# A change to a kernel

A Trainium2 kernel in raw Bass. Each change is traced through the code before it is run; then its result is given, and at the end why.

## The inputs

From the reference program:

~~~python
kernel_name = 'mk_xattn_ffn_d1_seqx_r2_272f84'
~~~

The reference program's inputs, by name, type and shape:

~~~text
x: float32 [2, 1024, 2048]
ctx_4096: float32 [2, 2048, 2048]
L0_xattn_x1_scale: float32 [1]
L0_xattn_x1_zp: float32 [1]
L0_xattn_x2_scale: float32 [1]
L0_xattn_x2_zp: float32 [1]
L0_ffn_W_base: float32 [2048, 2048]
L0_ffn_b_base: float32 [2048]
L0_ffn_W_router: float32 [8, 2048]
L0_ffn_lora_A: float32 [8, 16, 2048]
L0_ffn_lora_B: float32 [8, 2048, 16]
~~~

## The kernel

This version passes the check below. Parts that the changes do not touch are left out, as marked.

~~~python
import concourse.bass as bass
from concourse import mybir
from contextlib import ExitStack
FP32 = mybir.dt.float32
FP16 = mybir.dt.float16
I32 = mybir.dt.int32
U16 = mybir.dt.uint16
U8 = mybir.dt.uint8
ALU = mybir.AluOpType
ACT = mybir.ActivationFunctionType
AX = mybir.AxisListType
P = 128
BATCH = 2
TOKENS = 1024
D = 2048
KT = D // P
JT = D // P
CH = 512
NC = TOKENS // CH
W3 = 342
NCH = 3
QW = NCH * W3
PAIR = 2 * P
FOURS = [(0, PAIR, 2), (PAIR, PAIR, 4), (2 * PAIR, PAIR, 6), (3 * PAIR, QW - 3 * PAIR, 8)]
THREES = [(0, W3, 3), (W3, W3, 6), (2 * W3, W3, 8)]
def pieces(n):
    return FOURS if n < 3 else THREES
def last(n):
    return len(pieces(n)) - 1
RING = 4
NQ = 3
TT = TOKENS // P
E, R = 8, 16
AR = E * R + E
AR1 = AR + 1
EPS = 1e-5
ROUND = 1.5 * 2.0 ** 23
SQRT_D = 46.0
SCALING = 2.0
HALF = KT // 2
PAIRS = KT // 2
STEPS = BATCH * JT
GROUPS = [[0, 1, 2]] + [[n] for n in range(3, JT)] + [[JT, JT + 1]] + [[n] for n in range(JT + 2, STEPS)]
ORDER = [(0, 0), (1, 0), (0, 1), (1, 1), (2, 0), (2, 1)] + [(n, c) for c in (2, 3) for n in range(3)]
ORDER += [(n, c) for g in GROUPS[1:] for c in range(NCH) for n in g]
POS = {nc_: i for i, nc_ in enumerate(ORDER)}
ROWS = BATCH * TT
LN_GROUPS = [(0, 1), (1, 1), (2, 1), (3, 2), (5, 2), (7, 1), (8, 2), (10, 2), (12, 2), (14, 2)]
LN_OF = {t0 + m: (g, m) for g, (t0, w) in enumerate(LN_GROUPS) for m in range(w)}
STATS_AT = {3: 11, 6: 12, 7: 13, 9: 14, 11: 15}
SCALE_AT = {4: 7, 8: 8, 12: 9}
STD_AT = {3: 7, 7: 8, 11: 9}
BYTES_AT = {3: 10, 5: 11, 7: 12, 9: 13, 11: 14, 13: 15}
POOL_ROWS = [2, 4, 6, 9]
POOL_AT = {0: 2, 1: 4, 2: 6, 4: 9}
LOAD_AT = {3: 11, 6: 12, 8: 13, 10: 14, 12: 15}
FOLD_AT = {JT: (0,), JT + 2: (1, 2), JT + 3: (3,), JT + 4: (4,), JT + 5: (5,), JT + 6: (6,), JT + 7: (7,)}
ON_ACT = [0, 1] + list(range(4, STEPS, 2))
ON_DVE = [n for n in range(STEPS) if n not in ON_ACT]
EXPONENT = 0x7F800000
UNITS = JT // 2
PRODUCTS = 7
HOLES = 4
W_SLOTS = 10
PLAIN = NC * JT
DIFF_AT = [2, 3, 4, 6, 7, 8, 10, 11]
FIRST_MADE = {12: (0, 1), 13: (2, 3), 14: (4,), 15: (5, 6)}
MADE = [(0, 0, 1), (1, 1, 1), (4, 2, 4), (2, 2, 4), (3, 0, 4), (5, 1, 1), (6, 3, 4)]
SUMS = (2, 3, 4, 5)
MADE_AT = {p: k for k, (p, _, _) in enumerate(MADE)}
QUARTERS = [(0, 0), (1, 1), (0, 1), (1, 0)]
TAKES = 7
QUARTER_AT = [0, 3, 5, 6]
FREED = [0, 1, 2, 3, 5, 6, 7]
def xattn_ffn(nc, x, xT, ctx, s1, z1, s2, z2, w_t, w_n, bias, ar, b_t, outT):
    es = ExitStack()
    with es:
        base = (nc.sbuf_base + 31) // 32 * 32
        at = {"top": base}
        def take(name, nbytes):
            at[name] = at["top"]
            at["top"] += (nbytes + 31) // 32 * 32
            return at[name]
        def place(name, shape, dtype, offset):
            return nc.alloc_sbuf_tensor_at(name, shape, dtype, offset=offset)
        def small(name, shape, dtype=FP32):
            n = 1
            for d in shape[1:]:
                n *= d
            return place(name, shape, dtype, take(name, n * (2 if dtype == FP16 else 4)))
        XB = [take(f"xb{b}", JT * 2 * TOKENS * 2) for b in range(BATCH)]
        Q = take("q", KT * QW * 2)
        C = take("c", 2 * KT * P * 4)
        CR = take("cr", NQ * KT * P * 2)
        CU = take("cu", KT * P)
        ACC = take("acc", TOKENS * 4)
        XT = take("xt", 3 * TOKENS * 4)
        x2p = [place(f"x2p{b}", [P, JT, 2, TOKENS], FP16, XB[b]) for b in range(BATCH)]
        q1T = [place("q1T0", [P, KT, QW], FP16, XB[1]), place("q1T1", [P, KT, QW], FP16, Q)]
        ROW_AT = [XB[0], XB[1] + KT * QW * 2]
        ROW_SLOTS = [7, 2]
        rows = [[place(f"rows{b}_{s}", [P, D], FP32, ROW_AT[b] + s * D * 4) for s in range(ROW_SLOTS[b])] for b in range(BATCH)]
        q1u = [[place(f"q1u{b}_{s}", [P, D], U8, ROW_AT[b] + ROW_SLOTS[b] * D * 4 + s * D) for s in range(2)] for b in range(BATCH)]
        q1w = [[place(f"q1w{b}_{s}", [P, D // 2], FP16, ROW_AT[b] + ROW_SLOTS[b] * D * 4 + s * D) for s in range(2)] for b in range(BATCH)]
        folded = place("folded", [P, HALF, TOKENS], FP16, ROW_AT[1])
        ar_f = place("ar_f", [P, KT, AR], FP32, ROW_AT[1] + 2 * D * 4 + 2 * D)
        q1t = [place(f"q1t{s}", [P, PAIRS, P], U16, ROW_AT[1] + 2 * D * 4 + 2 * D + s * D) for s in range(2)]
        ctx_f = [place(f"ctx_f{s}", [P, KT * P], FP32, C + s * KT * P * 4) for s in range(2)]
        ctx_u = [place("ctx_u0", [P, KT * P], U8, CU), place("ctx_u1", [P, KT * P], U8, XB[1] + JT * 2 * TOKENS * 2 - KT * P)]
        ctx_q = [place(f"ctx_q{s}", [P, KT, P], FP16, CR + s * KT * P * 2) for s in range(NQ)]
        xt = [place(f"xt{s}", [P, TOKENS], FP32, XT + s * TOKENS * 4) for s in range(3)]
        acc = place("acc", [P, TOKENS], FP32, ACC)
        ar_p = [small(f"ar_p{s}", [P, KT, AR1], FP16) for s in range(2)]
        w_p = [[place(f"w_p{s}_{h}", [P, KT, P], FP16, Q + (2 * s + h) * KT * P * 2) for h in range(2)] for s in range(2)]
        w_f = [place(f"w_f{s}", [P, HALF, P], FP32, Q + 4 * KT * P * 2 + s * HALF * P * 4) for s in range(2)]
        w_r = [place("w_r0", [P, D // 2], FP32, Q + 4 * KT * P * 2 + 2 * HALF * P * 4), place("w_r1", [P, D // 2], FP32, at["ar_p0"])]
        gt = place("gt", [P, TT, E, E], FP32, C)
        eq = place("eq", [P, TT, E, E], FP32, C + CH * 4)
        h_wide = place("h_wide", [P, P], FP32, C + CH * 4)
        cent = place("cent", [P, TT, E, R], FP32, C + 2 * CH * 4)
        natT = place("natT", [3 * TT, BATCH, P], FP32, C + 4 * CH * 4)
        logit = place("logit", [P, TT, E], FP32, C + 4 * CH * 4 + BATCH * P * 4)
        rank = place("rank", [P, TT, E], FP32, C + 4 * CH * 4 + BATCH * P * 4 + TT * E * 4)
        ex = place("ex", [P, TT, E], FP32, C + 4 * CH * 4 + BATCH * P * 4 + 2 * TT * E * 4)
        xd = [place(f"xd{s}", [P, TOKENS], FP32, C + s * TOKENS * 4) for s in range(2)]
        xd_p = [place(f"xd_p{s}", [P, 2, TOKENS], FP16, C + (2 + s) * TOKENS * 4) for s in range(2)]
        w_q = [place(f"w_q{s}", [P, 2, CH], FP32, C + s * 2 * CH * 4) for s in range(4)]
        rstdB = place("rstdB", [P, TOKENS], FP32, CR)
        meanB = place("meanB", [P, TOKENS], FP32, CR + TOKENS * 4)
        shiftB = place("shiftB", [P, TOKENS], FP32, CR + 2 * TOKENS * 4)
        HW_AT = [CU, XT]
        hwT = [[place(f"hwT{b}_{h}", [P, TOKENS], FP16, HW_AT[b] + h * TOKENS * 2) for h in range(2)] for b in range(BATCH)]
        TAIL = CU + 2 * TOKENS * 2
        b_f = [place(f"b_f{s}", [P, P], FP32, TAIL + s * P * 4) for s in range(2)]
        b_p = [[place(f"b_p{s}_{h}", [P, P], FP16, TAIL + 2 * P * 4 + (2 * s + h) * P * 2) for h in range(2)] for s in range(2)]
        U_AT = [Q + 7 * CH * 8, Q + 7 * CH * 8 + CH * 4, XT + 2 * CH * 4, XT + 3 * CH * 4]
        u = [place(f"u{s}", [P, CH], FP32, U_AT[s]) for s in range(4)]
        sq = [place(f"sq{s}", [P, CH], FP32, XT + (4 + s) * CH * 4) for s in range(2)]
        SLOT_AT = [Q + n * CH * 8 for n in (6, 4, 5, 0, 1, 2)]
        w_slot = [place(f"w_slot{s}", [P, 2, 2, CH], FP16, SLOT_AT[s]) for s in range(W_SLOTS - HOLES)]
        p1c = place("p1c", [P, CH], FP32, Q + 3 * CH * 8)
        u2 = place("u2", [P, CH], FP32, Q + 3 * CH * 8 + CH * 4)
        u3 = place("u3", [P, CH], FP32, CU)
        ct = place("ct", [P, CH], FP32, CU + CH * 4)
        ident16 = small("ident16", [P, P], FP16)
        identF = small("identF", [P, P])
        ones16 = small("ones16", [P, P], FP16)
        onesF = small("onesF", [P, 1])
        stats = [small(f"stats{s}", [P, 4, 6]) for s in range(2)]
        mv = [small(f"mv{s}", [P, 2, 2]) for s in range(2)]
        mean1 = small("mean1", [P, BATCH * TT])
        std1 = small("std1", [P, BATCH * TT])
        lnt = [small(f"lnt{s}", [P, 7, 2]) for s in range(2)]
        eps = small("eps", [P, 1])
        par = small("par", [P, 24])
        asum = small("asum", [P, AR])
        nat = small("nat", [P, 2, BATCH * TT])
        nv = small("nv", [P, BATCH, 8, TT])
        bnd = small("bnd", [P, TT])
        red = small("red", [P, 4])
        spread = small("spread", [P, 2 * P])
        colt = small("colt", [P, 2])
        lower = small("lower", [P, E, E])
        tile1 = small("tile1", [P, 2, TT])
        bias_s = small("bias_s", [P, JT])
        wst = small("wst", [P, 2, 2, 4])
        w_max = small("w_max", [P, 2])
        w_exp = small("w_exp", [P, 2, 2])
        wsc = small("wsc", [P, JT, 2, 2])
        wsum = small("wsum", [P, JT])
        lsc = small("lsc", [P, 4])
        lsc2 = small("lsc2", [P, 2, 2])
        usc = small("usc", [P, 2, 5])
        xsT = small("xsT", [P, 1])
        h_max = small("h_max", [P, 2])
        h_exp = small("h_exp", [P, 2])
        hsc = small("hsc", [P, BATCH, 2])
        assert at["top"] <= nc.sbuf_usable_end, (at["top"], nc.sbuf_usable_end)
        def pc(i):
            return par[:, i:i + 1]
        S1, Z1, S2, Z2 = pc(0), pc(1), pc(2), pc(3)
        IS1, IS2, C1, C2, D1, D2 = pc(4), pc(5), pc(6), pc(7), pc(8), pc(9)
        RC1, RC2, LO1, HI1, LO2, HI2 = pc(10), pc(11), pc(12), pc(13), pc(14), pc(15)
        S12, ND1S, ND2S, DDS, YB = pc(16), pc(17), pc(18), pc(19), pc(20)
        T0, T1, T2 = pc(21), pc(22), pc(23)
        xs = small("xs", [P, 2, 2])
        asc = small("asc", [P, 2])
        assert at["top"] <= nc.sbuf_usable_end, (at["top"], nc.sbuf_usable_end)
        pair = [es.enter_context(nc.psum_tensor(f"pair{i}", [P, 2 * CH], FP32)) for i in range(4)]
        bank = [pair[i // 2][:, (i % 2) * CH:(i % 2 + 1) * CH] for i in range(8)]
        scratch = nc.dram_tensor("scratch", [8, P], FP32, kind="Internal").ap()
        x_kept = nc.dram_tensor("x_kept", [JT, P, TOKENS], FP32, kind="Internal").ap()
        xd_kept = nc.dram_tensor("xd_kept", [JT, P, 2, TOKENS], FP16, kind="Internal").ap()
        nat_rows = nc.dram_tensor("nat_rows", [BATCH, 3, TOKENS], FP32, kind="Internal").ap()
        def sem(name):
            return es.enter_context(nc.semaphore(name))
        par_landed = sem("par_landed")
        par_wide = sem("par_wide")
        par_turned = sem("par_turned")
        par_copied = sem("par_copied")
        par_step = sem("par_step")
        half_landed = sem("half_landed")
        const_ready = sem("const_ready")
        ones_set = sem("ones_set")
        rows_landed = [[sem(f"rows_landed{b}_{s}") for s in range(ROW_SLOTS[b])] for b in range(BATCH)]
        ln_stat = sem("ln_stat")
        ln_newton = sem("ln_newton")
        ln_var = sem("ln_var")
        ln_std = sem("ln_std")
        ln_scale = sem("ln_scale")
        q1_bytes = sem("q1_bytes")
        q1_bytes_pool = sem("q1_bytes_pool")
        q1_turned = sem("q1_turned")
        q1_moved = [sem(f"q1_moved{s}") for s in range(2)]
        q1T_copied = sem("q1T_copied")
        q1T_copied1 = sem("q1T_copied1")
        bound_step = sem("bound_step")
        bound_wide = sem("bound_wide")
        bound_turned = sem("bound_turned")
        xscale_ready = sem("xscale_ready")
        ctx_landed = [sem(f"ctx_landed{s}") for s in range(2)]
        ctx_bytes = sem("ctx_bytes")
        ctx_ready_act = sem("ctx_ready_act")
        ctx_ready_dve = sem("ctx_ready_dve")
        col_ready = sem("col_ready")
        col_added = sem("col_added")
        xt_landed = [sem(f"xt_landed{s}") for s in range(3)]
        x_stored = [sem(f"x_stored{s}") for s in range(3)]
        y_ready = sem("y_ready")
        y_taken = sem("y_taken")
        hi_done = sem("hi_done")
        sq_done = sem("sq_done")
        lo_done = sem("lo_done")
        acc_done = sem("acc_done")
        stat_ready = sem("stat_ready")
        fold_step = sem("fold_step")
        fold_ready = sem("fold_ready")
        ar_landed = sem("ar_landed")
        ar_max = sem("ar_max")
        ar_scaled = sem("ar_scaled")
        ar_hi = sem("ar_hi")
        ar_lo = sem("ar_lo")
        ar_summed = sem("ar_summed")
        asum_ready = sem("asum_ready")
        h_ready = sem("h_ready")
        nat_step = sem("nat_step")
        nat_std = sem("nat_std")
        route_step = sem("route_step")
# ... lines 249 to 307 left out
        MEAN, VE, STD, RS, RSX, MR, SH, NSM = range(8)
        H_BANKS = [[6, 0, 1], [2, 3, 4]]
        def h_tile(b, t):
            return bank[H_BANKS[b][t // 3]][:, (t % 3) * AR1:(t % 3 + 1) * AR1]
        def turned_bank(T):
            return bank[5 if T < TT and T % 2 else 6]
        def nat_bank(b):
            return bank[(7, 0)[b]]
        def h_turned_bank(b, c):
            return bank[(6, 0)[c] if b == 0 else (2, 3)[c]]
        def base_bank(m):
            return bank[(5, 7, 6, 0)[m % 4]]
        def bound_bank(i):
            return bank[(4, 6, 6)[i]][:, 0:P]
        def h_bound_bank(b):
            return bank[(1, 0)[b]][:, 3 * P:4 * P]
        def w_row(j, s):
            return w_r[s if j >= 2 else 0]
        def lora_bank(m):
            return bank[(1, 4)[m % 2]] if m < PLAIN else bank[(1, 4, 0)[(m - PLAIN) % 3]]
        PRODUCT_BANK = [2, 3, 5, 7, 6]
        def product_bank(i, p):
            return bank[PRODUCT_BANK[(PRODUCTS * i + p) % 5]]
        def w_of(i, p, part):
            s = (PRODUCTS * i + p) % W_SLOTS
            if s < HOLES:
                return x2p[1][:, 2 * s:2 * s + 2, part, CH:TOKENS]
            return w_slot[s - HOLES][:, part, :, :]
        first, second = slice(0, CH), slice(CH, TOKENS)
        X_OF = [(x2p[1], 0, first), (x2p[1], HALF, first), (x2p[0], 0, first), (x2p[0], HALF, second),
                (x2p[0], 0, second), (x2p[1], HALF, second), (x2p[0], HALF, first)]
        XD_AT = [2, 3, 4, 6]
        def x_of(p, k, part):
            t, k0, half = X_OF[p]
            return t[:, k0 + k, part, half]
        def out_at(m):
            if m < PLAIN - 4:
                return 0, m // NC, m % NC
            if m < PLAIN:
                return 0, JT - 2 + m % 2, (m - PLAIN + 4) // 2
            i, q = (m - PLAIN) // 4, (m - PLAIN) % 4
            h, c = QUARTERS[q]
            return 1, i + UNITS * h, c
        OUTS = PLAIN + 4 * UNITS
        LAST = [slice(h * CH // 2, (h + 1) * CH // 2) for h in range(2)]
        LAST_BANK = [2, 3]
        def kept(n):
            return len([m for m in range(JT, n + 1) if m % 3 == n % 3])
        def wait_ctx(engine, n):
            if n in ON_ACT:
                engine.wait_ge(ctx_ready_act, ON_ACT.index(n) + 1)
            else:
                engine.wait_ge(ctx_ready_dve, ON_DVE.index(n) + 1)
        def wait_bytes(engine, T):
            if T in POOL_ROWS:
                engine.wait_ge(q1_bytes_pool, POOL_ROWS.index(T) + 1)
            else:
                engine.wait_ge(q1_bytes, T + 1 - len([t for t in POOL_ROWS if t < T]))
        block = es.enter_context(nc.Block())
        @block.sync
        def _(sp):
# ... lines 369 to 378 left out
            def load_ctx(n):
                if n >= 2:
                    sp.wait_ge(ctx_bytes, n - 1)
                sp.dma_start(ctx_f[n % 2][:, :], ctx[n // JT, n % JT, :, :, :].rearrange("p k n -> p (k n)")).then_inc(ctx_landed[n % 2], 16)
            def load_xt(n):
                if n >= 3:
                    sp.wait_ge(sq_done, n - 2)
                    sp.wait_ge(lo_done, n - 2)
                    if n - 3 >= JT:
                        sp.wait_ge(x_stored[n % 3], 16 * kept(n - 3))
                b, j = n // JT, n % JT
                sp.dma_start(xt[n % 3][:, :], xT[j * P:(j + 1) * P, b * TOKENS:(b + 1) * TOKENS]).then_inc(xt_landed[n % 3], 16)
            def turn_rows(T):
                wait_bytes(sp, T)
                if T - TT >= 2:
                    sp.wait_ge(q1T_copied1, T - TT - 1)
                sp.dma_start_transpose(q1t[T % 2][:, :, :], q1u[1][T % 2][:, :].bitcast(U16)).then_inc(q1_moved[T % 2], 16)
# ... lines 396 to 416 left out
            load_rows(TT + 2)
            for n in range(3, STEPS):
                load_xt(n)
                if n + 3 < STEPS:
                    load_ctx(n + 3)
                if n == 3:
# ... lines 423 to 430 left out
            def load_wr(j, s):
                if j >= 2:
                    if j == 2:
                        sp.wait_ge(h_ready, BATCH * TT)
                    sp.wait_ge(w_summed, 2 * j)
                elif 2 * j + s:
                    sp.wait_ge(w_summed, 2 * j + s)
                sp.dma_start(w_row(j, s)[:, :], w_n[j * P:(j + 1) * P, s * (D // 2):(s + 1) * (D // 2)]).then_inc(wr_landed[s], 16)
            def load_wf(j):
                for s in range(2):
                    if j:
                        sp.wait_ge(w_lo, 2 * j - 1 + s)
                    sp.dma_start(w_f[s][:, :, :], w_t[j, :, s * HALF:(s + 1) * HALF, :]).then_inc(wf_landed[s], 16)
            def load_b(j):
                if j >= 2:
                    sp.wait_ge(b_step, 4 * j - 4)
                sp.dma_start(b_f[j % 2][:, :], b_t[:, j * P:(j + 1) * P]).then_inc(b_landed[j % 2], 16)
            def rows_out(b):
                sp.wait_ge(nat_copied, b + 1)
                sp.dma_start(nat_rows[b].rearrange("m (t p) -> (m t) p", p=P), natT[:, b, :]).then_inc(nat_out, 16)
            def rows_in(b, c):
                sp.wait_ge(nat_out, 16 * (b + 1))
                if b:
                    sp.wait_ge(u_ready, PLAIN - 2 + 2 * c)
                t = slice(c * CH, (c + 1) * CH) if b else slice(0, TOKENS)
                for m, dst in enumerate((rstdB, meanB, shiftB)):
                    sp.dma_start(dst[:, t], nat_rows[b, m:m + 1, t].to_broadcast([P, t.stop - t.start])).then_inc(spread_landed[b + c], 16)
            def load_x(m):
                b, j, c = out_at(m)
                sp.wait_ge(stored[m % 4], 16 * (m // 4))
                sp.dma_start(u[m % 4][:, :], x_kept[j, :, c * CH:(c + 1) * CH]).then_inc(xr_landed[m % 4], 16)
            def store(m):
                b, j, c = out_at(m)
                sp.wait_ge(u_ready, m + 1)
                sp.dma_start(outT[j * P:(j + 1) * P, b * TOKENS + c * CH:b * TOKENS + (c + 1) * CH], u[m % 4][:, :]).then_inc(stored[m % 4], 16)
# ... lines 466 to 475 left out
            def store_xd(k):
                sp.wait_ge(xd_lo, 2 * k + 2)
                for s in range(2):
                    sp.dma_start(xd_kept[k + UNITS * s, :, :, :], xd_p[s][:, :, :]).then_inc(xd_stored, 16)
            def xd_load(s):
                k0, half, m = ((0, first, PLAIN - 2), (HALF, second, PLAIN), (0, second, PLAIN), (HALF, first, PLAIN - 2))[s]
                sp.wait_ge(xd_stored, 32 * UNITS)
                sp.wait_ge(g_ready, m)
                sp.wait_ge(u_step, 3 * m)
                for h in range(2):
                    sp.dma_start(x2p[0][:, k0:k0 + HALF, h, half],
                                 xd_kept[k0:k0 + HALF, :, h, half].rearrange("j p t -> p j t")).then_inc(xd_back[s], 16)
# ... lines 488 to 501 left out
            def load_b2(i):
                if i:
                    sp.wait_ge(b2_step, 4 * i)
                else:
                    sp.wait_ge(b_step, 4 * JT)
                for s in range(2):
                    j = i + UNITS * s
                    sp.dma_start(b_f[s][:, :], b_t[:, j * P:(j + 1) * P]).then_inc(b2_landed[s], 16)
# ... lines 510 to 518 left out
            load_wf(1)
            for n in range(STEPS - 3, STEPS):
                sp.wait_ge(x_stored[n % 3], 16 * kept(n))
            sp.wait_ge(lo_done, STEPS)
            sp.wait_ge(acc_done, STEPS)
            rows_out(0)
            rows_in(0, 0)
# ... lines 526 to 596 left out
        def _(act):
            A = nc.scalar
# ... lines 599 to 602 left out
            def ln_std_of(g):
                t0, w = LN_GROUPS[g]
                act.wait_ge(ln_stat, 2 * (t0 + w))
                A.activation(std1[:, t0:t0 + w], mv[g % 2][:, 0:w, 1], ACT.Sqrt, bias=eps[:, :]).then_inc(ln_std, 1)
# ... lines 607 to 617 left out
            def ln_copy(T):
                b, t = T // TT, T % TT
                act.wait_ge(q1_turned, T + 1)
                A.activation(q1T[b][:, :, t * P:(t + 1) * P].rearrange("p (m e) t -> p m e t", e=2),
                             turned_bank(T).bitcast(U8).rearrange("p (m t e) -> p m e t", m=PAIRS, e=2),
                             ACT.Identity, bias=LO1).then_inc(q1T_copied, 1)
            def ctx_act_of(n):
                act.wait_ge(ctx_bytes, n + 1)
                if n >= NQ:
                    act.wait_ge(y_ready, POS[n - NQ, last(n - NQ)] + 1)
                A.activation(ctx_q[n % NQ][:, :, :].rearrange("p k n -> p (k n)"), ctx_u[n % 2][:, :], ACT.Identity, bias=LO2).then_inc(ctx_ready_act, 1)
            def col_add_of(n):
                act.wait_ge(col_ready, n + 1)
                act.wait_ge(y_taken, POS[n, last(n)] + 1)
                A.activation(xt[n % 3][:, :], xt[n % 3][:, :], ACT.Identity, bias=colt[:, n % 2:n % 2 + 1]).then_inc(col_added, 1)
# ... lines 633 to 640 left out
            def sq_of(n):
                if n >= 1:
                    act.wait_ge(acc_done, n)
                A.activation(pair[2][:, :], xt[n % 3][:, :], ACT.Square).then_inc(sq_done, 1)
# ... lines 645 to 667 left out
            ln_bytes_of(TT)
            for n in range(STEPS):
                col_add_of(n)
                if n == JT + 13:
# ... lines 672 to 676 left out
                if n == 0:
                    ctx_act_of(4)
                if n + 3 in ON_ACT and n + 3 > 4:
                    ctx_act_of(n + 3)
                if n in BYTES_AT:
# ... lines 682 to 715 left out
            def xd_high(k):
                act.wait_ge(xd_ready, k + 1)
                if k:
                    act.wait_ge(xd_stored, 32 * k)
                for s in range(2):
                    A.activation(xd_p[s][:, 0, :], xd[s][:, :], ACT.Copy, scale=xsT[:, 0:1]).then_inc(xd_hi, 1)
# ... lines 722 to 739 left out
            def p1_copy(i):
                act.wait_ge(product, PRODUCTS * i + 1)
                if i:
                    act.wait_ge(c_taken, TAKES * i - 5)
                A.activation(p1c[:, :], product_bank(i, 0)[:, :], ACT.Copy).then_inc(p1_copied, 1)
            w_sums(0)
            w_high(0)
            for b in range(BATCH):
# ... lines 748 to 754 left out
                if b == 0:
                    w_high(1)
            for n in range(STEPS - 3, STEPS):
                act.wait_ge(x_stored[n % 3], 16 * kept(n))
            lora_of(0)
# ... lines 760 to 792 left out
        def _(dve):
            V = nc.vector
# ... lines 795 to 828 left out
                V.tensor_tensor(n[:, 4, 0:w], n[:, 2, 0:w], n[:, 3, 0:w], ALU.mult).then_inc(ln_newton, 1)
                dve.wait_ge(ln_newton, 4 * g + 4)
                for m in range(w):
                    ins = V.scalar_tensor_tensor(n[:, 5, m:m + 1], n[:, 4, m:m + 1], n[:, 6, m:m + 1], Z1, ALU.mult, ALU.add)
                ins.then_inc(ln_scale, 1)
            def bound(b):
                m = mean1[:, b * TT:(b + 1) * TT]
                v = 6 * b
                V.scalar_tensor_tensor(bnd[:, :], m, -1.0, m, ALU.mult, ALU.max).then_inc(bound_step, 1)
                dve.wait_ge(bound_step, v + 1)
                V.scalar_tensor_tensor(bnd[:, :], std1[:, b * TT:(b + 1) * TT], SQRT_D, bnd[:, :], ALU.mult, ALU.add).then_inc(bound_step, 1)
                dve.wait_ge(bound_step, v + 2)
                V.tensor_reduce(red[:, 0:1], bnd[:, :], AX.X, ALU.max).then_inc(bound_step, 1)
                dve.wait_ge(bound_step, v + 3)
                V.tensor_scalar(red[:, 1:2], red[:, 0:1], YB, 1e-30, ALU.add, ALU.max).then_inc(bound_step, 1)
                dve.wait_ge(bound_step, v + 4)
                V.tensor_copy(spread[:, 0:P], red[:, 1:2].to_broadcast([P, P])).then_inc(bound_wide, 1)
            def xscale(b):
                dve.wait_ge(bound_turned, b + 1)
                V.tensor_reduce(red[:, 2:3], bound_bank(b), AX.X, ALU.max).then_inc(bound_step, 1)
                dve.wait_ge(bound_step, 6 * b + 5)
                V.tensor_scalar(red[:, 2:3].bitcast(I32), red[:, 2:3].bitcast(I32), EXPONENT, None, ALU.bitwise_and).then_inc(bound_step, 1)
                dve.wait_ge(bound_step, 6 * b + 6)
                V.reciprocal(red[:, 3:4], red[:, 2:3])
                V.tensor_scalar(xs[:, b, 1:2], red[:, 2:3], 2.0 ** -14, None, ALU.mult).then_inc(nat_prev, 1)
                dve.wait_ge(nat_prev, b + 1)
                V.tensor_scalar(xs[:, b, 0:1], red[:, 3:4], 2.0 ** 14, None, ALU.mult).then_inc(xscale_ready, 1)
            def ctx_ready_of(n):
                dve.wait_ge(ctx_bytes, n + 1)
                if n >= NQ:
                    dve.wait_ge(y_ready, POS[n - NQ, last(n - NQ)] + 1)
                V.tensor_scalar(ctx_q[n % NQ][:, :, :].rearrange("p k n -> p (k n)"), ctx_u[n % 2][:, :], LO2, None, ALU.add).then_inc(ctx_ready_dve, 1)
            def take_y(n, c):
                at = POS[n, c]
                dve.wait_ge(y_ready, at + 1)
                if c == 0:
                    dve.wait_ge(xt_landed[n % 3], 16 * (n // 3 + 1))
                else:
                    dve.wait_ge(y_taken, POS[n, c - 1] + 1)
                t0 = pieces(n)[c][0]
                w = min(pieces(n)[c][1], TOKENS - t0)
                if c == last(n):
                    if n >= 2:
                        dve.wait_ge(col_added, n - 1)
                    V.tensor_scalar(colt[:, n % 2:n % 2 + 1], bank[at % RING][:, w:w + 1], ND1S, None, ALU.mult).then_inc(col_ready, 1)
                t = slice(t0, t0 + w)
                V.scalar_tensor_tensor(xt[n % 3][:, t], bank[at % RING][:, 0:w], S12, xt[n % 3][:, t], ALU.mult, ALU.add).then_inc(y_taken, 1)
            def lo_of(n):
                b, j = n // JT, n % JT
                dve.wait_ge(hi_done, n + 1)
                V.scalar_tensor_tensor(x2p[b][:, j, 1, :], xt[n % 3][:, :], xs[:, b, 0:1], x2p[b][:, j, 0, :],
                                       ALU.mult, ALU.subtract).then_inc(lo_done, 1)
            def acc_of(n):
                b, j = n // JT, n % JT
                dve.wait_ge(sq_done, n + 1)
                if j == 0:
                    if b:
                        dve.wait_ge(stat_ready, b)
                    V.tensor_copy(acc[:, :], pair[2][:, :]).then_inc(acc_done, 1)
                else:
                    dve.wait_ge(acc_done, n)
                    V.tensor_tensor(acc[:, :], acc[:, :], pair[2][:, :], ALU.add).then_inc(acc_done, 1)
            V.memset(eps[:, :], EPS)
            V.memset(onesF[:, :], 1.0)
            V.memset(ones16[:, :], 1.0).then_inc(ones_set, 1)
            dve.wait_ge(half_landed, 16)
            for q in range(2):
                V.bn_stats(stats[0][:, q, :], rows[0][0][:, q * 512:(q + 1) * 512])
            dve.wait_ge(par_landed, 16 * 4)
            V.tensor_copy(acc[0:1, 0:4 * P].rearrange("p (a b) -> p a b", a=4),
                          acc[0:1, 4 * P:4 * P + 4].unsqueeze(2).to_broadcast([1, 4, P])).then_inc(par_wide, 1)
            dve.wait_ge(rows_landed[0][0], 16)
            for q in range(2, 4):
                ins = V.bn_stats(stats[0][:, q, :], rows[0][0][:, q * 512:(q + 1) * 512])
            ins.then_inc(ln_stat, 1)
            ln_stats_of(0)
            dve.wait_ge(par_turned, 1)
            V.tensor_copy(par[:, 0:4], bank[0][:, 0:4]).then_inc(par_copied, 1)
            dve.wait_ge(par_copied, 1)
            V.reciprocal(IS1, S1)
            V.reciprocal(IS2, S2)
            V.tensor_scalar(C1, Z1, ROUND, ROUND, ALU.add, ALU.subtract)
            V.tensor_scalar(C2, Z2, ROUND, ROUND, ALU.add, ALU.subtract).then_inc(par_step, 1)
            dve.wait_ge(par_step, 1)
            V.tensor_scalar(C1, C1, 0.0, 255.0, ALU.max, ALU.min)
            V.tensor_scalar(C2, C2, 0.0, 255.0, ALU.max, ALU.min).then_inc(par_step, 1)
            dve.wait_ge(par_step, 2)
            ln_scale_of(0)
            V.tensor_tensor(S12, S1, S2, ALU.mult)
            V.tensor_scalar(LO1, C1, -1.0, None, ALU.mult)
            V.tensor_scalar(LO2, C2, -1.0, None, ALU.mult).then_inc(par_step, 1)
            dve.wait_ge(const_ready, 2)
            V.tensor_copy(ident16[:, :], identF[:, :]).then_inc(par_step, 1)
            ln_stats_of(1)
            ln_scale_of(1)
            ln_stats_of(2)
            ln_scale_of(2)
            ln_stats_of(3)
            ln_stats_of(4)
            ln_scale_of(3)
            ln_stats_of(5)
            ln_stats_of(6)
            take_y(0, 0)
            ln_scale_of(4)
            ctx_ready_of(2)
            take_y(1, 0)
            take_y(0, 1)
            ln_stats_of(7)
            take_y(1, 1)
            ln_scale_of(5)
            take_y(2, 0)
            take_y(2, 1)
            V.tensor_tensor(D1, Z1, C1, ALU.subtract)
            V.tensor_tensor(D2, Z2, C2, ALU.subtract)
            V.scalar_tensor_tensor(T0, Z1, -1.0, Z1, ALU.mult, ALU.max)
            V.scalar_tensor_tensor(T1, Z2, -1.0, Z2, ALU.mult, ALU.max)
            for b in range(BATCH):
                ins = V.memset(q1T[b][:, :, TOKENS:QW], 1.0)
            ins.then_inc(par_step, 1)
            dve.wait_ge(par_step, 5)
            V.tensor_tensor(ND1S, D1, S12, ALU.mult)
            V.tensor_tensor(ND2S, D2, S12, ALU.mult)
            V.tensor_scalar(T1, T1, 255.0, None, ALU.add)
            V.tensor_tensor(T2, D1, D2, ALU.mult).then_inc(par_step, 1)
            dve.wait_ge(par_step, 6)
            V.tensor_scalar(ND1S, ND1S, -1.0, None, ALU.mult)
            V.tensor_scalar(ND2S, ND2S, -1.0, None, ALU.mult)
            V.scalar_tensor_tensor(T0, T0, 255.0, T1, ALU.add, ALU.mult)
            V.tensor_scalar(DDS, T2, S12, float(D), ALU.mult, ALU.mult).then_inc(par_step, 1)
            dve.wait_ge(par_step, 7)
            V.tensor_scalar(T0, T0, S12, float(D), ALU.mult, ALU.mult).then_inc(par_step, 1)
            dve.wait_ge(par_step, 8)
            V.scalar_tensor_tensor(YB, T0, -1.0, T0, ALU.mult, ALU.max).then_inc(par_step, 1)
            dve.wait_ge(par_step, 9)
            bound(0)
            ln_stats_of(TT)
            take_y(0, 2)
            ln_stats_of(TT + 1)
            take_y(1, 2)
            ln_scale_of(6)
            def ar_bound():
                V.memset(ar_p[0][:, :, AR:AR1], 1.0)
                V.memset(ar_p[1][:, :, AR:AR1], 0.0)
                V.memset(spread[:, P:2 * P], 1.0)
                dve.wait_ge(ar_landed, 16)
                V.tensor_reduce(red[:, 0:1], ar_f[:, :, :], AX.XY, ALU.max, apply_absolute_value=True).then_inc(ar_max, 1)
                dve.wait_ge(ar_max, 1)
                V.tensor_scalar(red[:, 1:2], red[:, 0:1], 1e-30, None, ALU.max).then_inc(ar_max, 1)
                dve.wait_ge(ar_max, 2)
                V.tensor_copy(spread[:, 0:P], red[:, 1:2].to_broadcast([P, P])).then_inc(bound_wide, 1)
            def ar_scale():
                dve.wait_ge(bound_turned, 3)
                V.tensor_reduce(red[:, 2:3], bound_bank(2), AX.X, ALU.max).then_inc(ar_max, 1)
                dve.wait_ge(ar_max, 3)
                V.tensor_scalar(red[:, 2:3].bitcast(I32), red[:, 2:3].bitcast(I32), EXPONENT, None, ALU.bitwise_and).then_inc(ar_max, 1)
                dve.wait_ge(ar_max, 4)
                V.reciprocal(red[:, 3:4], red[:, 2:3])
                V.tensor_scalar(asc[:, 1:2], red[:, 2:3], 2.0 ** -14, None, ALU.mult).then_inc(ar_max, 1)
                dve.wait_ge(ar_max, 5)
                V.tensor_scalar(asc[:, 0:1], red[:, 3:4], 2.0 ** 14, None, ALU.mult).then_inc(ar_scaled, 1)
            def ar_sum():
                V.tensor_reduce(asum[:, :], ar_f[:, :, :].rearrange("p k a -> p a k"), AX.X, ALU.add).then_inc(ar_summed, 1)
            def fold_of(t):
                c = slice(t * P, (t + 1) * P)
                if t == 0:
                    dve.wait_ge(q1T_copied1, TT)
                V.tensor_tensor(folded[:, :, c], q1T[1][:, 0:HALF, c], q1T[1][:, HALF:KT, c], ALU.add).then_inc(fold_step, 1)
                dve.wait_ge(fold_step, t + 1)
                V.tensor_tensor(folded[:, 0:HALF // 2, c], folded[:, 0:HALF // 2, c], folded[:, HALF // 2:HALF, c], ALU.add).then_inc(fold_ready, 1)
            def ar_low():
                dve.wait_ge(ar_hi, 1)
                V.scalar_tensor_tensor(ar_p[1][:, :, 0:AR], ar_f[:, :, :], asc[:, 0:1],
                                       ar_p[0][:, :, 0:AR], ALU.mult, ALU.subtract).then_inc(ar_lo, 1)
            take_y(2, 2)
            xscale(0)
            take_y(0, 3)
            ctx_ready_of(3)
            take_y(1, 3)
            take_y(2, 3)
            lo_of(0)
            acc_of(0)
            ln_stats_of(TT + 2)
            take_y(3, 0)
            lo_of(1)
            acc_of(1)
            for n in range(3, STEPS):
                if n == JT + 1:
                    take_y(n, 1)
                    xscale(1)
                    take_y(n - 1, 2)
                    ctx_ready_of(n + 2)
                    take_y(n, 2)
                    lo_of(n - 1)
                    acc_of(n - 1)
                    continue
                if n > 3:
                    take_y(n, 0)
                if n + 2 in ON_DVE:
                    ctx_ready_of(n + 2)
                if n in SCALE_AT:
                    ln_scale_of(SCALE_AT[n])
                if n != 3:
                    lo_of(n - 1)
                if n == JT:
                    take_y(n + 1, 0)
                else:
                    take_y(n, 1)
                if n == 3:
                    lo_of(n - 1)
                acc_of(n - 1)
                if n == JT:
                    take_y(n, 1)
                else:
                    take_y(n, 2)
                if n in STATS_AT:
                    ln_stats_of(STATS_AT[n])
                if n == JT - 1:
                    bound(1)
                for t in FOLD_AT.get(n, ()):
                    fold_of(t)
                if n == JT + 8:
                    ar_bound()
                if n == JT + 9:
                    ar_sum()
                if n == JT + 10:
                    ar_scale()
                if n == JT + 12:
                    ar_low()
            lo_of(STEPS - 1)
            acc_of(STEPS - 1)
            def w_bound_of(j):
                w = wst[:, j % 2, :, :]
                dve.wait_ge(b_landed[j % 2], 16 * (j // 2 + 1))
                V.tensor_reduce(w[:, 0, 2:3], b_f[j % 2][:, :], AX.X, ALU.max, apply_absolute_value=True).then_inc(b_step, 1)
                dve.wait_ge(w_summed, 2 * j + 2)
                dve.wait_ge(b_step, 4 * j + 1)
                V.tensor_scalar(wsum[:, j:j + 1], w[:, 0, 1:2], w[:, 1, 1:2], -1.0, ALU.add, ALU.mult)
                V.tensor_scalar(w_max[:, 0:1], w[:, 0, 0:1], w[:, 1, 0:1], 1e-30, ALU.add, ALU.max)
                V.tensor_scalar(w_max[:, 1:2], w[:, 0, 2:3], 1e-30, None, ALU.max).then_inc(w_bound, 1)
            def w_scale_of(j):
                dve.wait_ge(w_in, 16 * (j + 1))
                V.tensor_reduce(w_exp[:, 0, :], spread[:, :].rearrange("p (q a) -> p a q", a=2), AX.X, ALU.max).then_inc(w_step, 1)
                dve.wait_ge(w_step, 2 * j + 1)
                V.tensor_scalar(w_exp[:, 0, :].bitcast(I32), w_exp[:, 0, :].bitcast(I32), EXPONENT, None, ALU.bitwise_and).then_inc(w_step, 1)
                dve.wait_ge(w_step, 2 * j + 2)
                V.reciprocal(w_exp[:, 1, :], w_exp[:, 0, :])
                V.tensor_scalar(wsc[:, j, 1, :], w_exp[:, 0, :], 2.0 ** -14, None, ALU.mult).then_inc(b_step, 1)
                dve.wait_ge(b_step, 4 * j + 2)
                V.tensor_scalar(wsc[:, j, 0, :], w_exp[:, 1, :], 2.0 ** 14, None, ALU.mult).then_inc(w_scaled, 1)
                dve.wait_ge(w_scaled, j + 1)
                if j >= 2:
                    dve.wait_ge(g_ready, NC * (j - 1))
                V.tensor_scalar(b_p[j % 2][0][:, :], b_f[j % 2][:, :], wsc[:, j, 0, 1:2], None, ALU.mult).then_inc(b_step, 1)
                dve.wait_ge(b_step, 4 * j + 3)
                V.scalar_tensor_tensor(b_p[j % 2][1][:, :], b_f[j % 2][:, :], wsc[:, j, 0, 1:2], b_p[j % 2][0][:, :],
                                       ALU.mult, ALU.subtract).then_inc(b_step, 1)
            def lora_scale_of(j):
                V.tensor_tensor(lsc[:, j % 4:j % 4 + 1], wsc[:, j, 1, 1:2], hsc[:, 0, 1:2], ALU.mult).then_inc(lsc_ready, 1)
            def w_low(j):
                for s in range(2):
                    dve.wait_ge(w_hi, 2 * j + s + 1)
                    V.scalar_tensor_tensor(w_p[j % 2][1][:, s * HALF:(s + 1) * HALF, :].rearrange("p k o -> p (k o)"),
                                           w_f[s][:, :, :].rearrange("p k o -> p (k o)"), wsc[:, j, 0, 0:1],
                                           w_p[j % 2][0][:, s * HALF:(s + 1) * HALF, :].rearrange("p k o -> p (k o)"),
                                           ALU.mult, ALU.subtract).then_inc(w_lo, 1)
            w_bound_of(0)
            dve.wait_ge(asum_ready, 1)
            dve.wait_ge(stat_ready, BATCH)
            V.tensor_scalar(asum[:, :], bank[7][:, 64:64 + AR], asc[:, 0:1], None, ALU.mult)
            V.tensor_copy(nat[:, :, :].rearrange("p a g -> p (a g)"), bank[7][:, 0:2 * BATCH * TT]).then_inc(nat_prev, 1)
            dve.wait_ge(nat_prev, 3)
            w_scale_of(0)
            w_low(0)
            def natural(b):
                g = slice(b * TT, (b + 1) * TT)
                v = 4 * b - 1
                dve.wait_ge(h_ready, (b + 1) * TT)
                for q, n in enumerate(H_BANKS[b]):
                    t0, t1 = 3 * q, min(3 * q + 3, TT)
                    V.tensor_scalar(nv[:, b, MEAN, t0:t1],
                                    bank[n][:, 0:(t1 - t0) * AR1].rearrange("p (t r) -> p t r", r=AR1)[:, :, AR],
                                    xs[:, b, 1:2], 1.0 / D, ALU.mult, ALU.mult)
                V.tensor_scalar(nv[:, b, VE, :], nat[:, 1, g], 1.0 / D, EPS, ALU.mult, ALU.add).then_inc(nat_step, 1)
                dve.wait_ge(nat_step, v + 2)
                V.tensor_tensor(nv[:, b, RS, :], nv[:, b, MEAN, :], nv[:, b, MEAN, :], ALU.mult).then_inc(nat_step, 1)
                dve.wait_ge(nat_step, v + 3)
                V.tensor_tensor(nv[:, b, VE, :], nv[:, b, VE, :], nv[:, b, RS, :], ALU.subtract).then_inc(nat_step, 1)
                dve.wait_ge(nat_std, b + 1)
                V.reciprocal(nv[:, b, RS, :], nv[:, b, STD, :]).then_inc(nat_step, 1)
                dve.wait_ge(nat_step, v + 5)
                w = 14 * b
                V.tensor_tensor(nv[:, b, MR, :], nv[:, b, RS, :], nv[:, b, RS, :], ALU.mult).then_inc(route_step, 1)
                dve.wait_ge(route_step, w + 1)
                V.tensor_tensor(nv[:, b, MR, :], nv[:, b, MR, :], nv[:, b, VE, :], ALU.mult).then_inc(route_step, 1)
                dve.wait_ge(route_step, w + 2)
                V.tensor_scalar(nv[:, b, MR, :], nv[:, b, MR, :], -0.5, 1.5, ALU.mult, ALU.add).then_inc(route_step, 1)
                dve.wait_ge(route_step, w + 3)
                V.tensor_tensor(nv[:, b, RS, :], nv[:, b, MR, :], nv[:, b, RS, :], ALU.mult).then_inc(route_step, 1)
                dve.wait_ge(route_step, w + 4)
                V.tensor_scalar(nv[:, b, RSX, :], nv[:, b, RS, :], xs[:, b, 1:2], None, ALU.mult)
                V.tensor_tensor(nv[:, b, MR, :], nv[:, b, RS, :], nv[:, b, MEAN, :], ALU.mult)
                V.tensor_scalar(nv[:, b, SH, :], nat[:, 0, g], ND2S, DDS, ALU.mult, ALU.add)
                V.tensor_scalar(nv[:, b, NSM, :], nv[:, b, MEAN, :], xs[:, b, 0:1], -1.0, ALU.mult, ALU.mult)
                V.tensor_scalar(tile1[:, 0, :], nv[:, b, RS, :], xs[:, b, 1:2], asc[:, 1:2], ALU.mult, ALU.mult).then_inc(route_step, 1)
                dve.wait_ge(route_step, w + 5)
                V.memset(red[:, 2:3], 0.0).then_inc(nat_ready, 1)
            def route(b):
                w = 14 * b
                for t in range(TT):
                    h = h_tile(b, t)
                    if t == 0 and b > 0:
                        dve.wait_ge(h_turned, NC * b)
                    V.scalar_tensor_tensor(cent[:, t, :, :].rearrange("p e r -> p (e r)"), asum[:, 0:E * R],
                                           nv[:, b, NSM, t:t + 1], h[:, 0:E * R], ALU.mult, ALU.add)
                    V.scalar_tensor_tensor(logit[:, t, :], asum[:, E * R:AR],
                                           nv[:, b, NSM, t:t + 1], h[:, E * R:AR], ALU.mult, ALU.add)
                V.memset(red[:, 0:1], 0.0).then_inc(route_step, 1)
                dve.wait_ge(route_step, w + 6)
                V.tensor_tensor(logit[:, :, :], logit[:, :, :],
                                tile1[:, 0, :].unsqueeze(2).to_broadcast([P, TT, E]), ALU.mult).then_inc(route_step, 1)
                dve.wait_ge(route_step, w + 7)
                other = logit[:, :, :].unsqueeze(2).to_broadcast([P, TT, E, E])
                own = logit[:, :, :].unsqueeze(3).to_broadcast([P, TT, E, E])
                V.tensor_tensor(gt[:, :, :, :], other, own, ALU.is_gt)
                V.tensor_tensor(eq[:, :, :, :], other, own, ALU.is_equal)
                V.tensor_reduce(tile1[:, 1, :], logit[:, :, :], AX.X, ALU.max).then_inc(route_step, 1)
                dve.wait_ge(route_step, w + 8)
                V.tensor_tensor(eq[:, :, :, :], eq[:, :, :, :], lower[:, :, :].unsqueeze(1).to_broadcast([P, TT, E, E]), ALU.mult).then_inc(route_step, 1)
                dve.wait_ge(route_step, w + 9)
                V.tensor_tensor(gt[:, :, :, :], gt[:, :, :, :], eq[:, :, :, :], ALU.add)
                V.tensor_tensor(logit[:, :, :], logit[:, :, :],
                                tile1[:, 1, :].unsqueeze(2).to_broadcast([P, TT, E]), ALU.subtract).then_inc(route_step, 1)
                dve.wait_ge(route_step, w + 10)
                V.tensor_reduce(rank[:, :, :], gt[:, :, :, :], AX.X, ALU.add)
                dve.wait_ge(route_exp, b + 1)
                V.memset(red[:, 0:1], 0.0).then_inc(route_step, 1)
                dve.wait_ge(route_step, w + 11)
                V.scalar_tensor_tensor(ex[:, :, :].rearrange("p t e -> p (t e)"), rank[:, :, :].rearrange("p t e -> p (t e)"), 2.0,
                                       ex[:, :, :].rearrange("p t e -> p (t e)"), ALU.is_lt, ALU.mult).then_inc(route_step, 1)
                dve.wait_ge(route_step, w + 12)
                V.tensor_reduce(tile1[:, 0, :], ex[:, :, :], AX.X, ALU.add).then_inc(route_step, 1)
                dve.wait_ge(route_step, w + 13)
                V.reciprocal(tile1[:, 1, :], tile1[:, 0, :]).then_inc(route_step, 1)
                dve.wait_ge(route_step, w + 14)
                V.tensor_scalar(tile1[:, 1, :], tile1[:, 1, :], asc[:, 1:2], SCALING, ALU.mult, ALU.mult).then_inc(hw_step, 1)
                dve.wait_ge(hw_step, 2 * b + 1)
                V.tensor_tensor(ex[:, :, :], ex[:, :, :], tile1[:, 1, :].unsqueeze(2).to_broadcast([P, TT, E]), ALU.mult).then_inc(hw_step, 1)
                dve.wait_ge(hw_step, 2 * b + 2)
                for t in range(TT):
                    ins = V.tensor_tensor(cent[:, t, :, :], cent[:, t, :, :], ex[:, t, :].unsqueeze(2).to_broadcast([P, E, R]), ALU.mult)
                ins.then_inc(hw_ready, 1)
            def h_bound_of(b):
                dve.wait_ge(hw_ready, b + 1)
                V.tensor_reduce(h_max[:, 0:1], cent[:, :, :, :].rearrange("p t e r -> p (t e r)"), AX.X, ALU.max,
                                apply_absolute_value=True).then_inc(h_step, 1)
                dve.wait_ge(h_step, 6 * b + 1)
                V.tensor_scalar(h_max[:, 1:2], h_max[:, 0:1], 1e-30, None, ALU.max).then_inc(h_step, 1)
                dve.wait_ge(h_step, 6 * b + 2)
                V.tensor_copy(h_wide[:, :], h_max[:, 1:2].to_broadcast([P, P])).then_inc(h_bound, 1)
            def h_scale_of(b):
                dve.wait_ge(h_spread, b + 1)
                V.tensor_reduce(h_exp[:, 0:1], h_bound_bank(b), AX.X, ALU.max).then_inc(h_step, 1)
                dve.wait_ge(h_step, 6 * b + 3)
                V.tensor_scalar(h_exp[:, 0:1].bitcast(I32), h_exp[:, 0:1].bitcast(I32), EXPONENT, None, ALU.bitwise_and).then_inc(h_step, 1)
                dve.wait_ge(h_step, 6 * b + 4)
                V.reciprocal(h_exp[:, 1:2], h_exp[:, 0:1])
                V.tensor_scalar(hsc[:, b, 1:2], h_exp[:, 0:1], 2.0 ** -14, None, ALU.mult).then_inc(h_step, 1)
                dve.wait_ge(h_step, 6 * b + 5)
                V.tensor_scalar(hsc[:, b, 0:1], h_exp[:, 1:2], 2.0 ** 14, None, ALU.mult).then_inc(h_step, 1)
                dve.wait_ge(h_step, 6 * b + 6)
            def h_split_of(b):
                if b:
                    for n in range(STEPS - 3, STEPS):
                        dve.wait_ge(x_stored[n % 3], 16 * kept(n))
                for c in range(NC):
                    t = slice(c * CH, (c + 1) * CH)
                    n = NC * b + c
                    dve.wait_ge(h_turned, n + 1)
                    V.tensor_scalar(hwT[b][0][:, t], h_turned_bank(b, c)[:, :], hsc[:, b, 0:1], None, ALU.mult).then_inc(h_split, 1)
                    dve.wait_ge(h_split, 2 * n + 1)
                    V.scalar_tensor_tensor(hwT[b][1][:, t], h_turned_bank(b, c)[:, :], hsc[:, b, 0:1], hwT[b][0][:, t],
                                           ALU.mult, ALU.subtract).then_inc(h_split, 1)
# ... lines 1211 to 1259 left out
            def plain_out(m):
                j = out_at(m)[1]
                out_base(m)
                out_end(m, base_bank(m), wsc[:, j, 1, 0:1])
# ... lines 1264 to 1272 left out
            def xd_low(k):
                for s in range(2):
                    dve.wait_ge(xd_hi, 2 * k + s + 1)
                    V.scalar_tensor_tensor(xd_p[s][:, 1, :], xd[s][:, :], xsT[:, 0:1], xd_p[s][:, 0, :], ALU.mult, ALU.subtract).then_inc(xd_lo, 1)
# ... lines 1277 to 1304 left out
            def s_low(i, k):
                p, s, by = MADE[k]
                dve.wait_ge(s_hi, PRODUCTS * i + k + 1)
                V.scalar_tensor_tensor(w_of(i, p, 1), w_q[s][:, :, :], usc[:, i % 2, (3 if by == 4 else 2):(4 if by == 4 else 3)],
                                       w_of(i, p, 0), ALU.mult, ALU.subtract).then_inc(s_lo, 1)
            def make(i, k):
                if k in SUMS:
                    quarter_sum(i, k)
                s_low(i, k)
# ... lines 1314 to 1333 left out
            def quarter_out(i, q):
                out_base(PLAIN + 4 * i + q)
                take(i, QUARTER_AT[q])
                dve.wait_ge(c_taken, TAKES * i + QUARTER_AT[q] + 1)
                if q == 1:
                    take(i, 4)
                out_end(PLAIN + 4 * i + q, ct, usc[:, i % 2, 4:5])
# ... lines 1341 to 1423 left out
        def _(pool):
            G = nc.gpsimd
# ... lines 1426 to 1462 left out
            pool.wait_ge(par_step, 1)
            for n in range(STEPS):
                ctx_bytes_of(n)
                if n in (6, 7):
# ... lines 1467 to 1473 left out
            def roundtrip(src, done, value, row, out_sem, in_sem, count):
                a = src.shape[1]
                pool.wait_ge(done, value)
                pool.dma_start(scratch[row:row + a, :].rearrange("r p -> (r p)").rearrange("(p a) -> p a", a=a), src).then_inc(out_sem, 16)
                pool.wait_ge(out_sem, count)
                pool.dma_start(spread[:, 0:a * P], scratch[row:row + a, :].rearrange("r p -> (r p)").rearrange("(o q) -> o q", o=1).to_broadcast([P, a * P])).then_inc(in_sem, 16)
# ... lines 1480 to 1483 left out
        def _(pe):
            M = nc.tensor
# ... lines 1486 to 1500 left out
            def row_sum(T):
                b, t = T // TT, T % TT
                pe.wait_ge(q1T_copied, T + 1)
                for k in range(KT):
                    ins = M.matmul(bank[7][:, T:T + 1], q1T[b][:, k, t * P:(t + 1) * P], ones16[:, 0:1], start=(k == 0), stop=(k == KT - 1))
                return ins
# ... lines 1507 to 1518 left out
            def stat_sums(b):
                pe.wait_ge(acc_done, (b + 1) * JT)
                for t in range(TT):
                    g = BATCH * TT + b * TT + t
                    ins = M.matmul(bank[7][:, g:g + 1], acc[:, t * P:(t + 1) * P], onesF[:, 0:1], start=True, stop=True)
                ins.then_inc(stat_ready, 1)
            def lora_sums():
                pe.wait_ge(ar_summed, 1)
                M.matmul(bank[7][:, 64:64 + AR], spread[:, P:2 * P], asum[:, :], start=True, stop=True).then_inc(asum_ready, 1)
            def folded_sums():
                pe.wait_ge(fold_ready, TT)
                for t in range(TT):
                    for k in range(KT // 4):
                        M.matmul(bank[7][:, TT + t:TT + t + 1], folded[:, k, t * P:(t + 1) * P], ones16[:, 0:1], start=(k == 0), stop=(k == KT // 4 - 1))
            def turn_bound(i):
                pe.wait_ge(bound_wide, i + 1)
                M.transpose(bound_bank(i), spread[:, 0:P], identF[:, :]).then_inc(bound_turned, 1)
            def keep_busy(count):
                for _ in range(count):
                    M.matmul(bank[4][:, 0:P], ones16[:, :], ones16[:, :], start=True, stop=True)
# ... lines 1539 to 1570 left out
            chunk(2, 3)
            for n in range(3, STEPS):
                if n == JT:
                    chunk(n, 0)
# ... lines 1575 to 1594 left out
            def turn_nat(b):
                pe.wait_ge(nat_ready, b + 1)
                M.transpose(nat_bank(b)[0:3 * TT, 0:P], nv[:, b, RSX:SH + 1, :].rearrange("p m t -> p (m t)"), identF[:, :]).then_inc(nat_turned, 1)
            def turn_h(b):
                pe.wait_ge(hw_ready, b + 1)
                for c in range(NC):
                    for q in range(4):
                        ins = M.transpose(h_turned_bank(b, c)[:, q * P:(q + 1) * P], cent[:, 4 * c + q, :, :].rearrange("p e r -> p (e r)"), identF[:, :])
                    ins.then_inc(h_turned, 1)
            def turn_h_bound(b):
                pe.wait_ge(h_bound, b + 1)
                if b:
                    pe.wait_ge(nat_copied, 2)
                M.transpose(h_bound_bank(b), h_wide[:, :], identF[:, :]).then_inc(h_spread, 1)
            def h_products(b):
                for t in range(TT):
# ... lines 1611 to 1614 left out
                    if b == 0 and t == 3:
                        pe.wait_ge(y_taken, len(ORDER))
                        pe.wait_ge(col_ready, STEPS)
                    for q, (xh, ah) in enumerate(((0, 0), (1, 0), (0, 1))):
                        for k in range(KT):
# ... lines 1620 to 1622 left out
            h_products(0)
            pe.wait_ge(lo_done, STEPS)
            h_products(1)
            def lora(m, s, b, t):
                for q, (bh, hh) in enumerate(((0, 0), (0, 1), (1, 0))):
                    ins = M.matmul(lora_bank(m)[:, :], b_p[s][bh][:, :], hwT[b][hh][:, t], start=(q == 0), stop=(q == 2))
                ins.then_inc(g_ready, 1)
# ... lines 1630 to 1719 left out
def kernel(**inputs):
# ... lines 1721 to 1726 left out
    W = g["L0_ffn_W_base"]
# ... lines 1728 to 1741 left out
    for name, a in arrays.items():
        a = np.ascontiguousarray(a)
        feeds[f"in_{name}"] = a
        args.append(nc.dram_tensor(f"in_{name}", a.shape, mb.dt.from_np(a.dtype), kind="ExternalInput").ap())
    args.append(nc.dram_tensor("outT", (D, BATCH * TOKENS), mb.dt.float32, kind="ExternalOutput").ap())
# ... lines 1747 to 1751 left out
~~~

## The check

Each version is built for the chip and then run in the instruction-level simulator with its race detector on. The run must end, and the outputs must be finite and agree with the reference within bounds. A version can fail by a data race, a semaphore race, a deadlock, NaN or inf, wrong values, a read of memory that it has not written, or a refusal by the build. The simulator fills memory that was never written with NaN and refuses most reads of bytes that still belong to an earlier tile.

## Change 1, to the kernel above

~~~diff
--- before.py
+++ after.py
@@ -55,7 +55,7 @@
 POOL_AT = {0: 2, 1: 4, 2: 6, 4: 9}
 LOAD_AT = {3: 11, 6: 12, 8: 13, 10: 14, 12: 15}
 FOLD_AT = {JT: (0,), JT + 2: (1, 2), JT + 3: (3,), JT + 4: (4,), JT + 5: (5,), JT + 6: (6,), JT + 7: (7,)}
-ON_ACT = [0, 1] + list(range(4, STEPS, 2))
+ON_ACT = [0, 1] + list(range(4, STEPS))
 ON_DVE = [n for n in range(STEPS) if n not in ON_ACT]
 EXPONENT = 0x7F800000
 UNITS = JT // 2
~~~

### Trace

1. The diff has one hunk. `ON_ACT = [0, 1] + list(range(4, STEPS))` drops the step of 2. With STEPS = 32, `ON_ACT` becomes 0, 1, 4..31, and the derived `ON_DVE` shrinks from [2, 3, 5, 7, ..., 31] to [2, 3]. Touched: writers of `ctx_q[n % 3]`, readers of `ctx_u[n % 2]`, semaphores `ctx_ready_act` and `ctx_ready_dve`, and `wait_ctx`. No shape, bank or address moves.

2. Counts in `wait_ctx`. For n = 4 the index in `ON_ACT` is 2, so the wait is 3; for n = 5 it is 4; for n = 19 the index is 17 and the wait is 18; for n = 31 it is 30. For n = 2 and 3 the DVE waits are 1 and 2. These match if ACT issues 0, 1, 4, 5, 6, ... in order. The head with 0 and 1 is in left-out lines, which use no printed change.

3. ACT's issue order. `if n == 0: ctx_act_of(4)`; at n = 1, n + 3 = 4 fails `> 4`; at n = 2 comes 5, at n = 3 comes 6, at n = 16 comes 19, at n = 28 comes 31. At n = 29 the value 32 is not in the list. Each is issued once and ascending, so the counts hold on the ACT side.

4. Could the added ACT work deadlock? For n = 5, `ctx_act_of(5)` waits for `ctx_bytes` 6 and `y_ready` of (2, last). It stands after `col_add_of(2)`, which already waited for `y_taken` of (2, 3), so the second wait is already met. The load is `load_ctx(5)`, waiting for `ctx_bytes` 4. At n = 16, `ctx_act_of(19)` needs (16, 2), again already taken. PE needs ctx 17 at (17, 0), and ACT issues it at n = 14 after taking (14, 2), which precedes (17, 0) in `ORDER`. No cycle appears in the printed waits; `ctx_bytes_of` is partly left out.

5. DVE's calls. `ctx_ready_of(2)` and `ctx_ready_of(3)` are written out by hand and are still in `ON_DVE`. In the loop, `if n + 2 in ON_DVE` is false from n = 3 on, where n + 2 = 5, so those calls vanish. Is every loop call guarded? The branch `if n == JT + 1:` runs `take_y(n, 1)`, `xscale(1)`, `take_y(n - 1, 2)`, then `ctx_ready_of(n + 2)` with no test. At n = 17 this is `ctx_ready_of(19)`. Before the change 19 was odd and in `ON_DVE`, so the bare call was right. Now ACT also performs 19.

6. What the two instructions touch. ACT: `A.activation(ctx_q[1]..., ctx_u[1]..., ACT.Identity, bias=LO2)`. DVE: `V.tensor_scalar(ctx_q[1]..., ctx_u[1]..., LO2, ...)`. Both write the full [128, 2048] FP16 tile of `ctx_q[1]`.

7. Does anything order them? Both wait for `ctx_bytes` >= 20 and `y_ready` >= POS[16, 2] + 1. ACT reaches its instruction at n = 16 after `col_add_of(16)`, which waits for `y_taken` from DVE's `take_y(16, 2)`. On DVE that same `take_y(16, 2)` is the instruction immediately before `ctx_ready_of(19)`. So `y_taken` releases ACT without covering DVE's write. DVE has no wait on `ctx_ready_act`, and ACT's `ctx_act_of` has no wait on `ctx_ready_dve`. The engines run independently, as the Trainium skill's architecture overview states, so the writes are unordered.

8. Consumers. `wait_ctx(engine, 19)` takes the `ON_ACT` branch and waits only for `ctx_ready_act` >= 18. DVE's third increment of `ctx_ready_dve` has no waiter needing value 3. `wait_ctx` alone therefore does not hold PE's products of ctx 19 behind DVE's write of `ctx_q[1]`. The exact reads lie in partly left-out `chunk`, but the write pair of step 7 does not depend on them. The values are the same if `ctx_u[1]` still holds n = 19, so numeric damage is only possible, while the unordered pair is there on any schedule.

9. Is this a semaphore race first? Waits for `ctx_ready_dve` ask for 1 and 2; `y_ready` of (3, last) already gates later uses of slot 0, and the DVE increments come from one queue in order. The third increment lies many tiles after those waits. That closes.

10. The overlay `ctx_u1` sits on x2p[1][:, 15, 1, :]. Its last read, n = 31, is now on ACT at n = 28; `lo_of(31)` waits for `hi_done` 32 and for products built from that ctx. This closes.

11. Ranking: the certain fault is the doubled conversion of step 19, ACT and DVE both writing `ctx_q[1]` with no semaphore between them. Wrong values or a hang rank well below. The forecast is a data race reported around n = 16/17.

Verdict before the run: it fails with a data race (chance of passing: 3 in 100).

### Result

The version failed with a data race.

~~~text
RaceCondition: Single-core race (core 0)
WRITE(ctx_q1_79) without proper synchronization with prior op WRITE(ctx_q1_79) which is DVE instruction #343, but this WRITE is only synchronized with DVE instructions through #342.
Prior Instruction I-2799 : DVE TensorScalarPtr wait:S[y_ready]>=56 out=[dt.float16@ctx_q1_79_set:[[2048, 128], [1, 2048]]] in=[dt.uint8@ctx_u1_77_set:[[2048, 128], [1, 2048]], dt.float32@par_153_set+14:[[24, 128], [1, 1]]] op0=AluOpType.add reverse0=False op1=AluOpType.bypass reverse1=False apply_transpose=False is_tensor_scalar_addr=False is_scalar_tensor_tensor=False is_tensor_tensor_scan=False negate_second_output=False  update:S[ctx_ready_dve]++1
Current Instruction I-1184 : ACT Activation wait:S[y_ready]>=56 out=[dt.float16@ctx_q1_79_set:[[2048, 128], [1, 2048]]] in=[dt.uint8@ctx_u1_77_set:[[2048, 128], [1, 2048]], dt.float32@par_153_set+14:[[24, 128], [1, 1]], 1, 0] func=ActivationFunctionType.Identity  update:S[ctx_ready_act]++1
Prior Instruction Traceback:
  File 
~~~

## Trying a fix

Steps 5 to 7 found this: both writes of `ctx_q1` wait for `y_ready` 56, which is POS[16, 2] + 1, and DVE #343 is the untested `ctx_ready_of(n + 2)`. A repair must test `ON_DVE` there; the other bare calls, 2 and 3, remain listed.

~~~diff
--- before.py
+++ after.py
@@ -1017,5 +1017,6 @@
                     xscale(1)
                     take_y(n - 1, 2)
-                    ctx_ready_of(n + 2)
+                    if n + 2 in ON_DVE:
+                        ctx_ready_of(n + 2)
                     take_y(n, 2)
                     lo_of(n - 1)
~~~

With 19 absent from `ON_DVE`, DVE no longer converts it, and ACT remains the only writer. `ctx_ready_dve` ends at 2, the highest count that `wait_ctx` asks of it, and `ctx_ready_act` ends at 30 for n = 31. The remaining risk is a left-out line, likely in the Pool or PE block, that assumes DVE converts odd steps without going through `wait_ctx`. That weighs little, since the printed consumers derive from the lists. Chance of passing: 90 in 100.

The patched version passed the check.

The run confirms the repair in the simulator; the patched version was not run on a chip. The patch cures the fault: the test skips DVE's conversion of 19, and the split in `ON_ACT` stays whole. It gives up no order and no part of the change. The try's "must" is too strict: with 19 in `ON_ACT` alone, deleting the call would leave the same instructions as the test does. The printed bare call on ACT, `ctx_act_of(4)`, needs no test, since 4 is in `ON_ACT`.

## Why change 1 failed

The rule, from the message, is that writes of two engines to the same bytes need synchronization, and a wait that both engines share supplies none between them. In the kernel first shown, 19 was in `ON_DVE` only, so the bare call was the sole writer.

On a chip both engines compute `ctx_u[1]` plus `LO2`, so overlapping writes carry equal values while the bytes stay. Whether a late DVE read could meet newly converted bytes depends on the partly left-out `ctx_bytes_of`. Harm is unclear and not run.

The trace in hindsight. The forecast of a data race was right. Step 5 decided it, and steps 6 and 7 named the slot and the missing order; the message confirms them, with DVE as the prior writer. The deadlock question of step 4 leaned on partly left-out `ctx_bytes_of`, the reads of step 8 on `chunk`, and step 10 on the left-out lines that raise `hi_done`. The patched version keeps all of ACT's added conversions, so the doubts on `wait_ctx` counts, deadlock and the `ctx_u1` overlay are settled for the simulator. The extra `ctx_ready_dve` increment of step 9 goes with the skipped call.

To carry over. When a list that shares work between two engines is changed, check that each call on both engines, tested or bare, still agrees with the new list; a bare call that matched the old list can leave one buffer with two unordered writers.
